# Two layers of multi-head cross-attention with prompt tokens, sixteen batches

A Trainium2 kernel in raw Bass, and a series of changes to it. Each change is traced through the code, then its result is given.

The kernel runs 32 units, sixteen batches in each of two layers, as a software pipeline over steps −4 to 33. At step `t` every engine walks its own list, and an entry `(name, d, k)` works on unit `t + d` if `present` admits it; `steps[t >= B]` picks the list. Queries and keys are split into three bf16 parts, which SP stacks by DMA into two-slot rings `qs` and `ks`; the negated row maxima are stacked behind them, so that the `st` matmul gives scores with the maximum already subtracted. TensorE writes into the eight banks of `ps`, where the stages in `FILLS` take shared banks in turn through `claim_bank`, which waits until the previous fill has been consumed. Everything between engines is ordered by semaphores, most of whose waits count units.

## The inputs

The reference program's inputs, by name, type and shape:

~~~text
x: float32 [16, 256, 160]
ctx_2048: float32 [16, 64, 256]
fside_S_0: float32 [256]
L0_xattn_W_q: float32 [160, 160]
L0_xattn_W_k: float32 [256, 160]
L0_xattn_W_v: float32 [256, 160]
L0_xattn_W_k_ip: float32 [256, 160]
L0_xattn_W_v_ip: float32 [256, 160]
L0_xattn_W_out: float32 [160, 160]
L0_xattn_b_out: float32 [160]
L1_xattn_Wq: float32 [160, 160]
L1_xattn_Wk: float32 [160, 256]
L1_xattn_Wv: float32 [160, 256]
L1_xattn_Wk_ip: float32 [160, 256]
L1_xattn_Wv_ip: float32 [160, 256]
L1_xattn_Wo: float32 [160, 160]
L1_xattn_bo: float32 [160]
~~~

## The kernel

This version passes the check below. Parts that the changes do not touch are left out, as marked.

~~~python
from contextlib import ExitStack
import numpy as np
import concourse.bass as bass
from concourse import mybir
F32 = mybir.dt.float32
BF16 = mybir.dt.bfloat16
ALU = mybir.AluOpType
ACT = mybir.ActivationFunctionType
AX_X = mybir.AxisListType.X
B, S, C, E, T = 16, 256, 160, 256, 64
H, D = 20, 8
N_IP = 4
PAIRS, R = H // 2, 2 * D
HC = C // 2
HP = PAIRS // 2
ROWS = B * S
NT = (T - N_IP, T)
M2 = (2 * NT[0], 2 * NT[1])
SCALE = float(D) ** -0.5
EPS2 = 1e-24
SEM_SCALE = 0.5
Q_PARTS = (0, 0, 0, 1, 1, 2)
K_PARTS = (0, 1, 2, 0, 1, 0)
KR = 16 * len(Q_PARTS)
KM = KR + 4
V_COLS, NUM0, SUM0, QUAD0, VW_COLS = 16, 16, 24, 26, 32
KE = 2
IP_ROW = 32
Z1 = IP_ROW + H * N_IP
STEPS_UNROLLED = 4
N_G = 2 * B
# ... lines 32 to 48 left out
    c[:, C_ONE:C_ONE + 128] = 1
    rows = np.zeros((2, 4, 128), np.float32)
    for layer in range(2):
        for part in range(2):
            for hh in range(2):
                rows[layer, 2 * part + hh, hh * NT[layer]:(hh + 1) * NT[layer]] = 1
    bf16 = mybir.dt.np(BF16)
    return c, rows.astype(bf16), np.eye(128).astype(bf16)
class At:
    def __init__(self, base, i=None):
        self.base, self.i = base, i
    def n(self, mul=1, add=0):
        v = self.base * mul + add
        return v if self.i is None else self.i * (STEPS_UNROLLED * mul) + v
    def block(self, mul=1, add=0):
        v = self.base // 2 * mul + add
        return v if self.i is None else self.i * (STEPS_UNROLLED // 2 * mul) + v
    def plus(self, k):
        return At(self.base + k, self.i)
    @property
    def layer(self):
        return self.base // B
def need(eng, sem, n):
    if not isinstance(n, int) or n > 0:
        eng.wait_ge(sem, n)
def fixed(eng, v):
    return v if isinstance(v, int) else eng.snap(v)
PE_STEP = [
    [("st", 0, 0), ("st", 0, 1), ("y", -2, 0), ("u", 0, 0), ("st", 0, 2), ("q", 3, 0), ("setup", 3, 0), ("u", 0, 1),
     ("sc", 1, 0), ("st", 0, 3), ("sc", 1, 1), ("u", 0, 2), ("pv", 0, 0), ("sc", 1, 2), ("st", 0, 4), ("quad", 0, 0),
     ("sc", 1, 3), ("u", 0, 3), ("sc", 1, 4), ("ot", -1, 0), ("u", 0, 4), ("pv", 0, 1), ("ot", -1, 1), ("keys1", 1, 0),
     ("vk", 1, 0), ("vw", -1, 0), ("mt", 1, 0), ("quad", 0, 1), ("zt", -1, 0), ("pv", 0, 2), ("quad", 0, 2)],
    [("st", 0, 0), ("st", 0, 1), ("sc", 1, 0), ("sc", 1, 1), ("ot", -1, 0), ("ot", -1, 1), ("st", 0, 2), ("sc", 1, 2),
     ("sc", 1, 3), ("st", 0, 3), ("vk", 1, 0), ("q", 3, 0), ("st", 0, 4), ("sc", 1, 4), ("pv", 0, 0), ("mt", 1, 0),
     ("y", -2, 0), ("vw", -1, 0), ("pv", 0, 1), ("zt", -1, 0), ("pv", 0, 2)]]
ACT_STEP = [
    [("exp", 0, 0), ("exp", 0, 1), ("qh", 3, 0), ("kh", 3, 0), ("exp", 0, 2), ("qm", 3, 0), ("exp", 0, 3), ("km", 3, 0),
     ("setup", 3, 0), ("iplen", 2, 0), ("exp", 0, 4), ("rsq", -1, 0), ("keys1", 1, 0), ("ipe", -1, 0), ("mtev", 1, 0),
     ("ztev", -1, 0), ("otev", 0, 0)],
    [("exp", 0, 0), ("exp", 0, 1), ("rsq", -1, 0), ("ipe", -1, 0), ("exp", 0, 2), ("kh", 3, 0), ("exp", 0, 3), ("qh", 3, 0),
     ("exp", 0, 4), ("qm", 3, 0), ("km", 3, 0), ("mtev", 1, 0), ("ztev", -1, 0), ("otev", 0, 0)]]
DVE_STEP = [
    [("ysb", -2, 0), ("w", 0, 0), ("qr", 3, 0), ("w", 0, 1), ("red", 1, 0), ("red", 1, 1), ("w", 0, 2), ("red", 1, 2),
     ("red", 1, 3), ("w", 0, 3), ("red", 1, 4), ("neg", 1, 0), ("on", -1, 0), ("w", 0, 4), ("on", -1, 1), ("vprep", 1, 0),
     ("ipa", -1, 0), ("wz", -1, 0), ("ipm", -1, 0), ("ipr", -1, 0)],
    [("red", 1, 0), ("red", 1, 1), ("on", -1, 0), ("on", -1, 1), ("ipa", -1, 0), ("red", 1, 2), ("red", 1, 3),
     ("ipm", -1, 0), ("vprep", 1, 0), ("qr", 3, 0), ("red", 1, 4), ("neg", 1, 0), ("ipr", -1, 0), ("ysb", -2, 0), ("wz", -1, 0)]]
POOL_STEP = [
    [("ql", 3, 0), ("kr", 3, 0), ("kl", 3, 0), ("iplen", 2, 0), ("vpb", -1, 0), ("ipb", -1, 0), ("ipd", -1, 0),
     ("ipz", -1, 0), ("kmask", 4, 0)],
    [("ipb", -1, 0), ("ipd", -1, 0), ("kr", 3, 0), ("vpb", -1, 0), ("ipz", -1, 0), ("ql", 3, 0), ("kl", 3, 0), ("kmask", 4, 0)]]
SP_STEP = [[("cwd", 2, 0), ("qd", 3, 0), ("mtd", 1, 0), ("kd", 3, 0), ("outd", -2, 0)],
           [("cwd", 2, 0), ("outd", -2, 0), ("mtd", 1, 0), ("qd", 3, 0), ("kd", 3, 0)]]
FILLS = ("q", "ot", "sc", "vk", "mt", "zt", "vw", "y")
SHARED_BANKS = ((0, 1), (0, 1, 4, 5))
LAYER0_ONLY = ("u", "quad", "vw", "w", "wz", "rsq", "ipe", "ipr", "ipa", "ipb", "ipm", "ipd", "vpb", "ipz")
LAYER1_ONLY = ("outd",)
BY_BLOCK = ("kh", "km", "kmask", "kr", "kl", "kd")
ONCE = ("setup", "iplen", "keys1")
FIRST_STEP, LAST_STEP = -4, N_G + 1
LOOPS = {3: 2, B + 2: 2}
def present(what, g):
    if not 0 <= g < N_G or (what in BY_BLOCK and g % 2) or (what == "qd" and g % 2 == 0) or (what in ONCE and g):
        return False
    return not ((what in LAYER0_ONLY and g >= B) or (what in LAYER1_ONLY and g < B))
def stages_of(steps, t):
    return [(w, d, k) for w, d, k in steps[t >= B] if present(w, t + d)]
def bank_users():
    order, plan, last, turn = [], {}, {}, 0
    for t in range(FIRST_STEP, LAST_STEP + 1):
        banks = SHARED_BANKS[t >= B]
        for w, d, k in stages_of(PE_STEP, t):
            if w in FILLS:
                bank, turn = banks[turn % len(banks)], turn + 1
            elif w == "u":
                bank = 4 + (t + d + k) % 2
            else:
                continue
            f = (w, t + d, k)
            order.append((t, f))
            plan[f] = bank, last.get(bank)
            last[bank] = f
    return order, plan
def xattn_kernel(nc, xT, ctxT, ctx0, ctx1, side, WQ, WK, WKIP, WV, WVIP, WO0, WREM, WOP, WO1, BO,
                 consts, ones_rows, ident16, outT):
    order, plan = bank_users()
    with ExitStack() as stack:
        def sb(name, shape, dt=F32):
            return stack.enter_context(nc.sbuf_tensor(name, shape, dt))
        def sem(name):
            return stack.enter_context(nc.semaphore(name))
        cst = sb("cst", [128, C_END])
        id16 = sb("id16", [128, 128], BF16)
        wq = [sb(f"wq{n}", [HC, 2, C]) for n in range(2)]
        wk = [sb(f"wk{n}", [128, KE, C]) for n in range(2)]
# ... lines 144 to 162 left out
        krem = sb("krem", [HC, 2, 2, 128])
        qs = sb("qs", [128, 2, PAIRS, 2 * S], BF16)
        ks = [sb(f"ks{n}", [128, 2, PAIRS, 2, 128], BF16) for n in range(2)]
        mx = sb("mx", [128, 2, PAIRS, 2])
        mc = sb("mc", [128, 2, 2, 2, PAIRS], BF16)
        mt = sb("mt", [4 * PAIRS, 2, S], BF16)
        ipraw = sb("ipraw", [128, 4, 2, PAIRS, 2 * N_IP])
        pt = sb("pt", [128, 2, PAIRS, S])
        wt = sb("wt", [M2[0], 2, PAIRS, S])
        vb = [sb(f"vb{n}", [M2[n], 2, PAIRS, VW_COLS]) for n in range(2)]
        sim8 = sb("sim8", [M2[0], 2, N_IP])
        gram = sb("gram", [M2[0], 2, M2[0]])
        cw = sb("cw", [128, 2, KE, M2[0] + T + C])
        cw1 = sb("cw1", [128, 2, KE, M2[1]])
        vpb = sb("vpb", [HC, 2, 2, Z1])
        wz = sb("wz", [Z1, 2, C])
        ots = sb("ots", [128, 3, S])
        rs = sb("rs", [128, 2, PAIRS, 2])
        stat = sb("stat", [128, 2, PAIRS, 12])
        z = sb("z", [128, 2, 2, C + H * N_IP])
        zt = sb("zt", [128, 2, S])
        e40 = sb("e40", [128, 8, 2 * H])
        e160 = sb("e160", [128, 3, 2 * H, N_IP])
        ps = stack.enter_context(nc.psum_tensor("ps", [128, 8, 512], F32))
# ... lines 187 to 196 left out
        cw_in = [sem(f"cw_in{n}") for n in range(2)]
        sc_ps, red_done, m_hi, m_lo, mt_ps, mt_sb = (
            sem(n) for n in ("sc_ps", "red_done", "m_hi", "m_lo", "mt_ps", "mt_sb"))
        st_ps, exp_done, u_ps, w_done, core_done = (sem(n) for n in ("st_ps", "exp_done", "u_ps", "w_done", "core_done"))
        vk_ps, v_made, sim_made, gram_made, simv_made = (
# ... lines 202 to 210 left out
        def stats(lo, hi):
            return stat[:, :, :, lo:hi].rearrange("p t a c -> p (t a) c")
        def by_head(ap):
            return ap.rearrange("p (a h) -> p a h", h=2)
        def consumed(f, a):
# ... lines 216 to 226 left out
            return {"mt": mt_sb, "zt": zt_sb, "vw": wz_made, "y": y_sb}[what], a.n(1, 1)
        def bank_of(what, a, k):
            return plan[what, a.base, k][0]
        def claim_bank(pe, what, a, k):
            if a.i is None:
                bank, before = plan[what, a.base, k]
                if before:
                    pe.wait_ge(*consumed(before, At(before[1])))
                return bank
            bank, before = plan[what, a.base + STEPS_UNROLLED, k]
            pe.wait_ge(*consumed(before, At(before[1] - STEPS_UNROLLED, a.i)))
            assert bank == plan[what, a.base, k][0]
            return bank
        def run(steps, stages, before_loop=None):
            def body(t):
                for what, d, k in stages_of(steps, t.base):
                    stages[what](t.plus(d), k)
# ... lines 244 to 259 left out
        def _(sp):
# ... lines 261 to 264 left out
            for n in range(2):
                for slot in range(2):
                    for b2 in range(2):
                        sp.dma_start(ks[n][KR:KM, slot, :, b2, :],
                                     ones_rows[n].unsqueeze(1).broadcast_to([4, PAIRS, 128])).then_inc(rows_in, 16)
            for n in range(2):
                sp.dma_start(cw[:, n, :, M2[0] + T:], WV[0]).then_inc(rest_in, 16)
            sp.dma_start(id16[:, :], ident16).then_inc(rest_in, 16)
            sp.dma_start(x[:, :, 2 * S:4 * S], xT[:, :, 2 * S:4 * S]).then_inc(x_in[1], 16)
            sp.dma_start(wk[1][:, :, :], WK[1]).then_inc(rest_in, 16)
# ... lines 275 to 283 left out
            def load_context(a, _):
                n = a.base % 2
                dst, src, first = ((cw[:, n, :, 0:M2[0] + T], ctx0, 0) if a.layer == 0
                                   else (cw1[:, n, :, :], ctx1, B))
                batch = fixed(sp, a.n(1, -first))
                need(sp, vk_ps, a.n(1, -1))
                sp.dma_start(dst, src[bass.ds(batch, 1)].rearrange("o p k t -> (o p) k t")).then_inc(cw_in[n], 16)
            def store(a, _):
                c = fixed(sp, a.n(S, -ROWS))
                sp.wait_ge(y_sb, a.n(1, 1))
                sp.dma_start(outT[:, :, bass.ds(c, S)], x[:, :, bass.ds(c, S)]).then_inc(out_done, 16)
            def stack_keys(a, _):
                sp.wait_ge(k_l, a.block(1, 1))
                slot = a.base // 2 % 2
                for j, part in enumerate(K_PARTS):
                    sp.dma_start(ks[a.layer][16 * j:16 * j + 16, slot, :, :, :], kp[:, part]).then_inc(k_stacked, 16)
            def stack_queries(a, _):
                sp.wait_ge(q_l, a.n(1, 1))
                slot = a.base // 2 % 2
                for j, part in enumerate(Q_PARTS):
                    sp.dma_start(qs[16 * j:16 * j + 16, slot, :, :], qp[:, part]).then_inc(q_stacked, 16)
            def stack_maxima(a, _):
                sp.wait_ge(mt_sb, a.n(1, 1))
                slot, b2 = a.base // 2 % 2, a.base % 2
                sp.dma_start(qs[KR:KM, slot, :, b2 * S:(b2 + 1) * S], mt[:, b2, :]).then_inc(m_stacked[b2], 16)
            run(SP_STEP, {"cwd": load_context, "outd": store, "kd": stack_keys, "qd": stack_queries,
                          "mtd": stack_maxima})(sp)
            sp.wait_ge(out_done, 16 * B)
        @block.tensor
        def _(pe):
            def accumulate(out, pairs_, sem_=None, **kw):
                for n, (l, r) in enumerate(pairs_):
                    last = nc.tensor.matmul(out, l, r, start=(n == 0), stop=(n == len(pairs_) - 1), **kw)
                if sem_ is not None:
                    last.then_inc(sem_, 1)
            def project_keys(layer, n):
                for half in range(2):
                    accumulate(ps[0:HC, 2 + 2 * half + n, :],
                               [(wk[layer][:, e, half * HC:(half + 1) * HC], ca[:, e, n * 512:(n + 1) * 512])
                                for e in range(KE)], setup_ps)
            ipc = ca[:, :, :].rearrange("p k (b t) -> p k b t", t=T)[:, :, :, T - N_IP:]
            def project_prompts(w, bank):
                for half in range(2):
                    accumulate(ps[0:HC, bank, half * 64:(half + 1) * 64],
                               [(w[:, e, half * HC:(half + 1) * HC], ipc[:, e]) for e in range(KE)], setup_ps)
# ... lines 329 to 332 left out
            project_prompts(wkip, 6)
            def setup(a, _):
                project_keys(0, 1)
                pe.wait_ge(kv_in[1], 16)
                project_prompts(wvip, 7)
                pe.wait_ge(w_in, 32)
                pe.wait_ge(sq_made, 1)
                accumulate(ps[0:128, 7, 128:192], [(cst[:, C_ONE:C_ONE + 128], ipsq[:, e, :]) for e in range(KE)],
                           setup_ps)
            def keys1(a, _):
                pe.wait_ge(setup_sb, 8)
                pe.wait_ge(rest_in, 16 * 12)
                for n in range(2):
                    project_keys(1, n)
            def q(a, _):
                half, lay = a.base % 2, a.layer
                if lay == 0:
                    if a.base == 0:
                        pe.wait_ge(w_in, 32)
                        pe.wait_ge(x_in[0], 16)
                    elif a.base == 2:
                        pe.wait_ge(x_in[1], 16)
                    elif a.base == 4:
                        pe.wait_ge(x_in[2], 16)
                else:
                    pe.wait_ge(y_sb, a.block(2, 2 - B))
                bank = claim_bank(pe, "q", a, 0)
                rows = bass.ds(a.block(2 * S, -lay * ROWS), 2 * S)
                accumulate(ps[0:HC, bank, :], [(wq[lay][:, h, half * HC:(half + 1) * HC], x[:, h, rows])
                                               for h in range(2)], q_ps)
            def sc(a, f):
                slot, b2 = a.base // 2 % 2, a.base % 2
                if f == 0:
                    pe.wait_ge(q_stacked, a.block(16 * len(Q_PARTS), 16 * len(Q_PARTS)))
                    pe.wait_ge(k_stacked, a.block(16 * len(K_PARTS), 16 * len(K_PARTS)))
                bank = claim_bank(pe, "sc", a, f)
                units = [(f // 2, 4 * (f % 2) + n) for n in range(4)] if f < 4 else [(n // 2, 8 + n % 2) for n in range(4)]
                for n, (tile, pair) in enumerate(units):
                    c = b2 * S + tile * 128
                    last = nc.tensor.matmul(ps[:, bank, n * 128:(n + 1) * 128], qs[0:KR, slot, pair, c:c + 128],
                                            ks[a.layer][0:KR, slot, pair, b2, :], start=True, stop=True)
                last.then_inc(sc_ps, 1)
            def mt_(a, _):
                pe.wait_ge(m_lo, a.n(1, 1))
                if a.base == 0:
                    pe.wait_ge(rest_in, 16 * 12)
                bank = claim_bank(pe, "mt", a, 0)
                for tile in range(2):
                    last = nc.tensor.matmul(ps[0:4 * PAIRS, bank, tile * 128:(tile + 1) * 128],
                                            mc[:, tile].rearrange("p a b c -> p (a b c)"), id16[:, :], start=True, stop=True)
                last.then_inc(mt_ps, 1)
            def st(a, c):
                slot, b2, m = a.base // 2 % 2, a.base % 2, M2[a.layer]
                if c == 0:
                    pe.wait_ge(m_stacked[b2], a.block(16, 16))
                    if a.base in (0, B):
                        pe.wait_ge(rows_in, 16 * 8)
                if a.base == 0 and c == 0:
                    pe.wait_ge(setup_sb, 12)
                need(pe, exp_done, a.n(5, c - 1))
                for n in range(2):
                    pair = 2 * c + n
                    last = nc.tensor.matmul(ps[0:m, 2 + (a.base + c) % 2, n * S:(n + 1) * S],
                                            ks[a.layer][0:KM, slot, pair, b2, 0:m],
                                            qs[0:KM, slot, pair, b2 * S:(b2 + 1) * S], start=True, stop=True)
                last.then_inc(st_ps, 1)
            def u(a, c):
                if c == 0:
                    pe.wait_ge(gram_made, a.n(1, 1))
                pe.wait_ge(exp_done, a.n(5, c + 1))
                need(pe, w_done, a.n(5, c - 1))
                nc.tensor.matmul(ps[0:M2[0], 4 + (a.base + c) % 2, :], gram[:, a.base % 2, :],
                                 pt[0:M2[0], a.base % 2, 2 * c:2 * c + 2, :].rearrange("p a b -> p (a b)"),
                                 start=True, stop=True).then_inc(u_ps, 1)
            def out_of(pair):
                j, grp = pair % 4, pair // 4
                return ps[32 * j:32 * j + VW_COLS, 6 + grp // 2, (grp % 2) * S:(grp % 2 + 1) * S]
            def group(grp):
                return range(4 * grp, min(4 * grp + 4, PAIRS))
            def pv(a, grp):
                if grp == 0:
                    need(pe, ot_sb, a.n(1, 0))
                    if a.base == 0:
                        pe.wait_ge(setup_sb, 12)
                    pe.wait_ge(v_made if a.layer else simv_made, a.n(1, 1))
                    if a.base in (0, B):
# ... lines 419 to 421 left out
                for pair in group(grp):
                    last = nc.tensor.matmul(out_of(pair), vb[a.layer][:, a.base % 2, pair, :],
                                            pt[0:m, a.base % 2, pair, :], start=(grp != 1),
                                            stop=(a.layer == 1), skip_group_check=True)
                if grp == 2 and a.layer == 1:
                    last.then_inc(core_done, 1)
            def quad(a, grp):
                pe.wait_ge(w_done, a.n(5, (2, 4, 5)[grp]))
                for pair in group(grp):
                    last = nc.tensor.matmul(out_of(pair), cst[0:M2[0], C_QSEL:C_QSEL + VW_COLS],
                                            wt[:, a.base % 2, pair, :], start=False, stop=True, skip_group_check=True)
                if grp == 2:
                    last.then_inc(core_done, 1)
            def vk(a, _):
                n = a.base % 2
                pe.wait_ge(cw_in[n], a.block(16, 16))
                if a.base in (0, B):
                    pe.wait_ge(rest_in, 16 * 12)
                bank = claim_bank(pe, "vk", a, 0)
                m = M2[a.layer]
                if a.layer == 0:
                    accumulate(ps[0:m, bank, 0:T + C], [(cw[:, n, e, 0:m], cw[:, n, e, m:m + T + C])
                                                        for e in range(KE)], vk_ps)
                else:
                    accumulate(ps[0:m, bank, 0:C], [(cw1[:, n, e, :], wv1[:, e, :]) for e in range(KE)], vk_ps)
            def vw(a, _):
                pe.wait_ge(vpb_made, a.n(1, 1))
                bank = claim_bank(pe, "vw", a, 0)
                accumulate(ps[0:Z1, bank, 0:C], [(vpb[:, a.base % 2, h, :], wop[:, h, :]) for h in range(2)], vw_ps)
            def ot(a, tile):
                pe.wait_ge(ot_sb, a.n(1, 1))
                bank = claim_bank(pe, "ot", a, tile)
                for grp in range(3):
                    p = 32 * len(group(grp))
                    last = nc.tensor.transpose(ps[:, bank, grp * 128:grp * 128 + p],
                                               ots[0:p, grp, tile * 128:(tile + 1) * 128], cst[0:p, C_ID:C_ID + p])
                last.then_inc(ot_ps, 1)
            def zt_(a, _):
                if a.layer == 0:
                    pe.wait_ge(ip_z, a.n(1, 1))
                pe.wait_ge(z_made, a.n(2, 2))
                bank = claim_bank(pe, "zt", a, 0)
                for tile in range(2):
                    for h, (lo, hi) in enumerate(((0, 128), (128, C + H * N_IP)) if a.layer == 0 else ((0, HC), (HC, C))):
                        last = nc.tensor.transpose(ps[0:hi - lo, bank, h * S + tile * 128:h * S + (tile + 1) * 128],
                                                   z[:, a.base % 2, tile, lo:hi], ident)
                last.then_inc(zt_ps, 1)
            def y(a, _):
                pe.wait_ge(zt_sb, a.n(1, 1))
                if a.layer == 0:
                    pe.wait_ge(wz_made, a.n(1, 1))
                bank = claim_bank(pe, "y", a, 0)
                for mh in range(2):
                    cols = slice(mh * HC, (mh + 1) * HC)
                    if a.layer == 0:
                        ops = [(wo0[:, cols], zt[:, 0, :]), (wz[:, a.base % 2, cols], zt[0:Z1, 1, :])]
                    else:
                        ops = [(wo1[:, h, cols], zt[0:HC, h, :]) for h in range(2)]
                    accumulate(ps[0:HC, bank, mh * S:(mh + 1) * S], ops, y_ps if mh else None)
            def settle(t):
                last = {plan[f][0]: f for step, f in order if step < t}
                for bank in SHARED_BANKS[t >= B]:
                    pe.wait_ge(*consumed(last[bank], At(last[bank][1])))
            run(PE_STEP, {"q": q, "sc": sc, "mt": mt_, "st": st, "u": u, "pv": pv, "quad": quad, "vk": vk, "vw": vw,
                          "ot": ot, "zt": zt_, "y": y, "setup": setup, "keys1": keys1}, settle)(pe)
        @block.scalar
        def _(act):
# ... lines 489 to 495 left out
            def keep_keys(layer, n, first):
                for half in range(2):
                    act.wait_ge(setup_ps, first + half)
                    nc.scalar.copy(kt[layer][:, half, 8 * n:8 * n + 8, 0:NT[layer]],
                                   ps[0:HC, 2 + 2 * half + n, :].rearrange("p (b t) -> p b t", t=T)[:, :, 0:NT[layer]]
                                   ).then_inc(setup_sb, 1)
            keep_keys(0, 0, 1)
            act.wait_ge(setup_ps, 4)
            for half in range(2):
                nc.scalar.copy(kt[0][:, half, :, T - N_IP:],
                               ps[0:HC, 6, half * 64:(half + 1) * 64].rearrange("p (b t) -> p b t", t=N_IP)).then_inc(setup_sb, 1)
            def setup(a, _):
                keep_keys(0, 1, 5)
                act.wait_ge(setup_ps, 9)
                nc.scalar.copy(vipt[:, :, :, :].rearrange("p h b t -> p (h b t)"), ps[0:HC, 7, 0:128]).then_inc(setup_sb, 1)
                nc.scalar.copy(inv[:, 0, :], ps[:, 7, 128:192]).then_inc(setup_sb, 1)
            def iplen(a, _):
                act.wait_ge(inv_step, 1)
                nc.scalar.activation(inv[:, 1, :], inv[:, 0, :], ACT.Ln).then_inc(act_chain, 1)
                act.wait_ge(act_chain, 1)
                nc.scalar.activation(inv[:, 1, :], inv[:, 1, :], ACT.Exp, scale=-0.5).then_inc(inv_step, 1)
            def keys1(a, _):
                for n in range(2):
                    keep_keys(1, n, 10 + 2 * n)
            def otev(a, _):
                act.wait_ge(core_done, a.n(1, 1))
                need(act, ot_ps, a.n(2, 0))
                nc.scalar.copy(ots[:, 0:2, :].rearrange("p a b -> p (a b)"), ps[:, 6, :])
                nc.scalar.copy(ots[0:64, 2, :], ps[0:64, 7, 0:S]).then_inc(ot_sb, 1)
            def qh(a, _):
                half = a.base % 2
                act.wait_ge(q_ps, a.n(1, 1))
                need(act, q_stacked, a.block(16 * len(Q_PARTS), 0))
                nc.scalar.copy(qp[:, 0, half, :], ps[0:HC, bank_of("q", a, 0), :]).then_inc(q_h, 1)
            def qm(a, _):
                act.wait_ge(q_r, a.n(1, 1))
                nc.scalar.copy(qp[:, 1, a.base % 2, :], qr[:, :]).then_inc(q_m, 1)
            def kh(a, _):
                act.wait_ge(k_mask, a.block(1, 1))
                need(act, k_stacked, a.block(16 * len(K_PARTS), 0))
                nc.scalar.copy(kp[:, 0, :, :, :].rearrange("p a b c -> p (a b c)"), kmk[:, :, :, :].rearrange("p a b c -> p (a b c)")).then_inc(k_h, 1)
            def km(a, _):
                act.wait_ge(k_r, a.block(1, 1))
                nc.scalar.copy(kp[:, 1, :, :, :].rearrange("p a b c -> p (a b c)"), krem[:, :, :, :].rearrange("p a b c -> p (a b c)")).then_inc(k_m, 1)
            def exp(a, c):
                m = M2[a.layer]
                act.wait_ge(st_ps, a.n(5, c + 1))
                if c == 0:
                    need(act, core_done, a.n(1, -1))
                nc.scalar.activation(pt[0:m, a.base % 2, 2 * c:2 * c + 2, :].rearrange("p a b -> p (a b)"),
                                     ps[0:m, 2 + (a.base + c) % 2, :], ACT.Exp, scale=SCALE).then_inc(exp_done, 1)
            def rsq(a, _):
                act.wait_ge(ip_q2, a.n(1, 1))
                nc.scalar.activation(e40[:, 2, :], e40[:, 1, :], ACT.Ln).then_inc(act_chain, 1)
                act.wait_ge(act_chain, a.n(1, 2))
                nc.scalar.activation(e40[:, 3, :], e40[:, 2, :], ACT.Exp, scale=-0.5).then_inc(ip_rsq, 1)
            def ipe(a, _):
                act.wait_ge(ip_less, a.n(1, 1))
                nc.scalar.activation(e160[:, 2, :, :], e160[:, 1, :, :], ACT.Exp).then_inc(ip_exp, 1)
            def mtev(a, _):
                act.wait_ge(mt_ps, a.n(1, 1))
                need(act, m_stacked[a.base % 2], a.block(16, 0))
                nc.scalar.copy(mt[:, a.base % 2, :], ps[0:4 * PAIRS, bank_of("mt", a, 0), 0:S]).then_inc(mt_sb, 1)
            def ztev(a, _):
                act.wait_ge(zt_ps, a.n(1, 1))
                need(act, y_ps, a.n(1, 0))
                bank = bank_of("zt", a, 0)
                if a.layer == 0:
                    nc.scalar.copy(zt[:, 0, :], ps[:, bank, 0:S])
                    nc.scalar.copy(zt[0:Z1, 1, :], ps[0:Z1, bank, S:2 * S]).then_inc(zt_sb, 1)
                else:
                    nc.scalar.copy(zt[0:HC, :, :], ps[0:HC, bank, :].rearrange("p (a b) -> p a b", a=2)).then_inc(zt_sb, 1)
            run(ACT_STEP, {"otev": otev, "qh": qh, "qm": qm, "kh": kh, "km": km, "exp": exp, "rsq": rsq, "ipe": ipe,
                           "mtev": mtev, "ztev": ztev, "setup": setup, "iplen": iplen, "keys1": keys1})(act)
        @block.vector
        def _(dve):
            for n in range(2):
                nc.vector.memset(vb[n][:, :, :, :], 0.0).then_inc(zeroed, 1)
            nc.vector.memset(vpb[:, :, :, 0:IP_ROW], 0.0).then_inc(zeroed, 1)
            dve.wait_ge(c_in[0], 32)
            dve.wait_ge(c_in[1], 16)
            ipc = ca[:, :, :].rearrange("p k (b t) -> p k b t", t=T)[:, :, :, T - N_IP:]
            for e in range(KE):
                last = nc.vector.tensor_tensor(ipsq[:, e, :].rearrange("p (b t) -> p b t", t=N_IP), ipc[:, e], ipc[:, e], ALU.mult)
            last.then_inc(sq_made, 1)
            dve.wait_ge(w_in, 32)
            dve.wait_ge(zeroed, 3)
            for n, col in ((0, C_MHH0), (1, C_MHH1)):
                for ring in range(2):
                    nc.vector.tensor_copy(vb[n][:, ring, :, SUM0:SUM0 + 2],
                                          cst[0:M2[n], col:col + 2].unsqueeze(1).broadcast_to([M2[n], PAIRS, 2])).then_inc(vsum, 1)
            def qr_(a, _):
                half = a.base % 2
                dve.wait_ge(q_h, a.n(1, 1))
                need(dve, q_l, a.n(1, 0))
                nc.vector.tensor_tensor(qr[:, :], ps[0:HC, bank_of("q", a, 0), :], qp[:, 0, half, :],
                                        ALU.subtract).then_inc(q_r, 1)
            def w(a, c):
                dve.wait_ge(u_ps, a.n(5, c + 1))
                if c == 0:
                    need(dve, core_done, a.n(1, -1))
                r = a.base % 2
                nc.vector.tensor_tensor(wt[:, r, 2 * c:2 * c + 2, :].rearrange("p a b -> p (a b)"),
                                        ps[0:M2[0], 4 + (a.base + c) % 2, :],
                                        pt[0:M2[0], r, 2 * c:2 * c + 2, :].rearrange("p a b -> p (a b)"),
                                        ALU.mult).then_inc(w_done, 1)
            def on(a, tile):
                dve.wait_ge(ot_ps, a.n(2, tile + 1))
                o = ps[:, bank_of("ot", a, tile), 0:PAIRS * VW_COLS].rearrange("p (a c) -> p a c", c=VW_COLS)
                if tile == 0:
                    need(dve, z_made, a.n(2, 0))
                nc.vector.reciprocal(rs[:, tile, :, :], o[:, :, SUM0:SUM0 + 2]).then_inc(r_made, 1)
                if a.layer == 0:
                    need(dve, ip_fused, a.n(1, 0))
                    nc.vector.tensor_copy(stat[:, tile, :, :], o[:, :, NUM0:NUM0 + 12]).then_inc(stat_made, 1)
                need(dve, zt_ps, a.n(1, -1))
                dve.wait_ge(r_made, a.n(2, tile + 1))
                nc.vector.tensor_tensor(z[:, a.base % 2, tile, 0:C].rearrange("p (a b c) -> p a b c", b=2, c=D),
                                        o[:, :, 0:R].rearrange("p a (b c) -> p a b c", c=D),
                                        rs[:, tile, :, :].unsqueeze(3).broadcast_to([128, PAIRS, 2, D]),
                                        ALU.mult).then_inc(z_made, 1)
            def red(a, f):
# ... lines 618 to 621 left out
                parts = [(f // 2, 4 * (f % 2), 4, 0)] if f < 4 else [(0, 8, 2, 0), (1, 8, 2, 256)]
                for tile, p0, np_, c0 in parts:
                    o = ps[:, bank_of("sc", a, f), c0:c0 + np_ * 128].rearrange("p (a c) -> p a c", c=128)
                    if a.layer == 0:
                        nc.vector.tensor_copy(ipraw[:, a.base % 4, tile, p0:p0 + np_, :], o[:, :, M2[0]:128])
                    nc.vector.tensor_reduce(mx[:, tile, p0:p0 + np_, :],
                                            o[:, :, 0:2 * nt].rearrange("p a (h t) -> p a h t", t=nt),
                                            AX_X, ALU.max).then_inc(red_done, 1)
            def neg(a, _):
                dve.wait_ge(red_done, a.n(6, 6))
                need(dve, mt_ps, a.n(1, 0))
                src = mx[:, :, :, :].rearrange("p t a h -> p t h a")
                nc.vector.tensor_scalar(mc[:, :, 0, :, :], src, -1.0, None, ALU.mult).then_inc(m_hi, 1)
                dve.wait_ge(m_hi, a.n(1, 1))
                for tile in range(2):
                    last = nc.vector.scalar_tensor_tensor(mc[:, tile, 1, :, :], src[:, tile], -1.0, mc[:, tile, 0, :, :],
                                                          ALU.mult, ALU.subtract)
                last.then_inc(m_lo, 1)
            def ipa(a, _):
                dve.wait_ge(stat_made, a.n(2, 2))
                need(dve, ip_fused, a.n(1, 0))
                nc.vector.scalar_tensor_tensor(by_head(e40[:, 0, :]), stats(8, 10), EPS2, stats(8, 10),
                                               ALU.mult, ALU.mult).then_inc(ip_least, 1)
                dve.wait_ge(ip_least, a.n(1, 1))
                nc.vector.tensor_tensor(by_head(e40[:, 1, :]), by_head(e40[:, 0, :]), stats(10, 12),
                                        ALU.max).then_inc(ip_q2, 1)
                dve.wait_ge(ip_q2, a.n(1, 1))
                nc.vector.tensor_scalar(e40[:, 0, :], e40[:, 1, :], -0.5, None, ALU.mult).then_inc(ip_half, 1)
            def ipm(a, _):
                dve.wait_ge(ip_fused, a.n(1, 1))
                nc.vector.tensor_reduce(e40[:, 7, :], e160[:, 0, :, :], AX_X, ALU.max).then_inc(ip_max, 1)
            def ipr(a, _):
                dve.wait_ge(ip_exp, a.n(1, 1))
                nc.vector.tensor_reduce(e40[:, 5, :], e160[:, 2, :, :], AX_X, ALU.add).then_inc(ip_sum, 1)
                dve.wait_ge(ip_sum, a.n(1, 1))
                nc.vector.reciprocal(e40[:, 6, :], e40[:, 5, :]).then_inc(ip_rec, 1)
            def vprep(a, _):
                m, r, lay = M2[a.layer], a.base % 2, a.layer
                dve.wait_ge(vk_ps, a.n(1, 1))
                need(dve, core_done, a.n(1, -1))
                o = ps[0:m, bank_of("vk", a, 0), :]
                mv, v0 = (C_MV1, 0) if lay else (C_MV0, T)
                nc.vector.tensor_tensor(vb[lay][:, r, :, 0:R], o[:, v0:v0 + C].rearrange("p (a c) -> p a c", c=R),
                                        cst[0:m, mv:mv + R].unsqueeze(1).broadcast_to([m, PAIRS, R]),
                                        ALU.mult).then_inc(v_made, 1)
                if lay:
# ... lines 668 to 679 left out
                nc.vector.tensor_copy(vb[0][:, r, :, NUM0:NUM0 + 8],
                                      sim8[:, :, :].rearrange("p a b -> p (a b)").unsqueeze(1).broadcast_to([m, PAIRS, 8])
                                      ).then_inc(simv_made, 1)
            def wz_(a, _):
                dve.wait_ge(vw_ps, a.n(1, 1))
                need(dve, y_ps, a.n(1, -1))
                nc.vector.tensor_tensor(wz[:, a.base % 2, :], ps[0:Z1, bank_of("vw", a, 0), 0:C], wrem[:, :],
                                        ALU.add).then_inc(wz_made, 1)
            def ysb(a, _):
                dve.wait_ge(y_ps, a.n(1, 1))
                bank = bank_of("y", a, 0)
                rows = bass.ds(a.n(S, -a.layer * ROWS), S)
                for mh in range(2):
                    last = nc.vector.scalar_tensor_tensor(x[:, mh, rows], ps[0:HC, bank, mh * S:(mh + 1) * S],
                                                          bo[:, a.layer, mh:mh + 1], x[:, mh, rows], ALU.add, ALU.add)
                last.then_inc(y_sb, 1)
# ... lines 696 to 698 left out
        def _(pool):
            tt = nc.gpsimd.tensor_tensor
            def iplen(a, _):
                pool.wait_ge(setup_sb, 8)
                nc.gpsimd.tensor_scalar(inv[:, 0, :], inv[:, 0, :], EPS2, None, ALU.max).then_inc(inv_step, 1)
# ... lines 704 to 717 left out
                last.then_inc(simw_made, 1)
            def kmask(a, _):
                lay, nt = a.layer, NT[a.layer]
                if a.base == 0:
# ... lines 722 to 740 left out
            def flat(ap):
                return ap.rearrange("p a b c -> p (a b c)")
            def kr(a, _):
                pool.wait_ge(k_h, a.block(1, 1))
                tt(flat(krem[:, :, :, :]), flat(kmk[:, :, :, :]), flat(kp[:, 0, :, :, :]), ALU.subtract).then_inc(k_r, 1)
            def kl(a, _):
                pool.wait_ge(k_m, a.block(1, 1))
                tt(flat(kp[:, 2, :, :, :]), flat(krem[:, :, :, :]), flat(kp[:, 1, :, :, :]), ALU.subtract).then_inc(k_l, 1)
            def ql(a, _):
                half = a.base % 2
                pool.wait_ge(q_m, a.n(1, 1))
                tt(qp[:, 2, half, :], qr[:, :], qp[:, 1, half, :], ALU.subtract).then_inc(q_l, 1)
            def linked(a, per, k, ins):
                ins.then_inc(pool_chain, 1)
                pool.wait_ge(pool_chain, a.n(per, k))
            IPC = 7
            def ipb(a, _):
                pool.wait_ge(ip_half, a.n(1, 1))
                pool.wait_ge(ip_rsq, a.n(1, 1))
# ... lines 760 to 771 left out
                tt(e160[:, 0, :, :], e160[:, 0, :, :], e160[:, 1, :, :], ALU.add).then_inc(ip_fused, 1)
            def ipd(a, _):
                pool.wait_ge(ip_max, a.n(1, 1))
                tt(e160[:, 1, :, :], e160[:, 0, :, :], e40[:, 7, :].unsqueeze(2).broadcast_to([128, 2 * H, N_IP]),
                   ALU.subtract).then_inc(ip_less, 1)
            def ipz(a, _):
                pool.wait_ge(ip_rec, a.n(1, 1))
                if a.base == 0:
# ... lines 780 to 790 left out
            def vpb_(a, _):
                if a.base == 0:
                    pool.wait_ge(zeroed, 3)
                need(pool, vw_ps, a.n(1, -1))
                for half in range(2):
                    last = tt(vpb[:, a.base % 2, half, IP_ROW:].rearrange("p (h n) -> p h n", n=N_IP),
                              vipt[:, half, bass.ds(a.n(), 1), :].broadcast_to([HC, H, N_IP]),
                              cst[0:HC, C_MVH + half * H:C_MVH + (half + 1) * H].unsqueeze(2).broadcast_to([HC, H, N_IP]),
                              ALU.mult)
                last.then_inc(vpb_made, 1)
            run(POOL_STEP, {"kmask": kmask, "kr": kr, "kl": kl, "ql": ql, "ipb": ipb, "ipd": ipd,
                            "ipz": ipz, "vpb": vpb_, "iplen": iplen})(pool)
def kernel(x, ctx_2048, fside_S_0, L0_xattn_W_q, L0_xattn_W_k, L0_xattn_W_v, L0_xattn_W_k_ip, L0_xattn_W_v_ip,
# ... lines 804 to 807 left out
    def tiles(w, p):
        w = np.asarray(w)
        return w.reshape(-1, p, w.shape[1]).transpose(1, 0, 2)
# ... lines 811 to 841 left out
    for name, a in data.items():
        a = np.ascontiguousarray(a)
        arrays["in_" + name] = a
        args[name] = nc.dram_tensor("in_" + name, a.shape, mybir.dt.from_np(a.dtype), kind="ExternalInput").ap()
    args["outT"] = nc.dram_tensor("out_T", (HC, 2, ROWS), F32, kind="ExternalOutput").ap()
# ... lines 847 to 850 left out
~~~

## The check

Each version is built for the chip and then run in the instruction-level simulator with its race detector on. The run must end, and the outputs must be finite and agree with the reference within bounds. A version can fail by a data race (a PSUM bank conflict among them), a semaphore race, a deadlock, NaN or inf, wrong values, a read of memory that it has not written, or a refusal by the build. The simulator fills memory that was never written with NaN and refuses most reads of bytes that still belong to an earlier tile.

## Change 1, to the kernel above

~~~diff
--- before.py
+++ after.py
@@ -94,10 +94,13 @@
     [("red", 1, 0), ("red", 1, 1), ("on", -1, 0), ("on", -1, 1), ("ipa", -1, 0), ("red", 1, 2), ("red", 1, 3),
      ("ipm", -1, 0), ("vprep", 1, 0), ("qr", 3, 0), ("red", 1, 4), ("neg", 1, 0), ("ipr", -1, 0), ("ysb", -2, 0), ("wz", -1, 0)]]
 POOL_STEP = [
-    [("ql", 3, 0), ("kr", 3, 0), ("kl", 3, 0), ("iplen", 2, 0), ("vpb", -1, 0), ("ipb", -1, 0), ("ipd", -1, 0),
-     ("ipz", -1, 0), ("kmask", 4, 0)],
+    [("iplen", 2, 0)],
+    [("kmask", 4, 0), ("ipb", -1, 0), ("kr", 3, 0), ("ipd", -1, 0), ("kl", 3, 0), ("vpb", -1, 0),
+     ("ipz", -1, 0), ("ql", 3, 0)],
     [("ipb", -1, 0), ("ipd", -1, 0), ("kr", 3, 0), ("vpb", -1, 0), ("ipz", -1, 0), ("ql", 3, 0), ("kl", 3, 0), ("kmask", 4, 0)]]
-SP_STEP = [[("cwd", 2, 0), ("qd", 3, 0), ("mtd", 1, 0), ("kd", 3, 0), ("outd", -2, 0)],
+SP_STEP = [
+    [("cwd", 2, 0), ("qd", 3, 0), ("mtd", 1, 0), ("kd", 3, 0)],
+    [("cwd", 2, 0), ("qd", 3, 0), ("mtd", 1, 0), ("kd", 3, 0), ("outd", -2, 0)],
            [("cwd", 2, 0), ("outd", -2, 0), ("mtd", 1, 0), ("qd", 3, 0), ("kd", 3, 0)]]
 FILLS = ("q", "ot", "sc", "vk", "mt", "zt", "vw", "y")
 SHARED_BANKS = ((0, 1), (0, 1, 4, 5))
~~~

The change gives `POOL_STEP` and `SP_STEP` a third list each, in front of or between the existing ones, and reorders some of their stages. Two things are to be checked: whether the `POOL_STEP` list that `steps[t >= B]` selects before step `B` contains every Pool stage whose semaphores other engines await, and whether the `SP_STEP` list selected from `B` on issues its DMAs in an order whose waits can all be met.

`steps[t >= B]` indexes with False or True, so only entries 0 and 1 are ever taken. For steps −4 to 15 Pool's list is `[("iplen", 2, 0)]`, a stage in `ONCE`, which runs at step −2. `kmask`, `kr`, `kl` and `ql` first appear at step 16. ScalarE reaches `kh` of base 0 at step −3 and waits with `act.wait_ge(k_mask, a.block(1, 1))`, a count of 1.

Pool's `iplen`, ahead of every `kmask`, waits for `setup_sb` at 8. ScalarE raises it four times before its steps; the other four are in `setup`, behind `kh` in step −3. So `kh` waits for `kmask`, `kmask` stands behind `iplen`, `iplen` waits for `setup`, and `setup` stands behind `kh`.

SP's entry 1 puts `outd` last. What SP issues in step `t` is awaited only later: `cwd` by `vk` and `mtd` by `st` of step `t + 1`, `qd` and `kd` by `sc` from step `t + 1`, on ScalarE `qd` by `qh`, `kd` by `kh` and `mtd` by `mtev`, also from step `t + 1`, and `outd` by the final wait. That order can be met; Pool's circle deadlocks.

Verdict: it deadlocks.

Result: the version deadlocked.

~~~text
DeadlockException: Deadlock detected!
simulate(): machine quiescent with 21 timeline(s) still parked — deadlock:
  core 0 I-3536: parked on SemWait { wait: SyncWait { sync_type: semaphore, id: 122, ant_name: Some("k_mask"), wait_mode: sem_ge_imm, wait_value: Some(1), wait_reg: None }, receive_overhead_ns: 8 }
  core 0 I-3538: parked on DeviceAcquire { device: Engine { engine: Activation, component: WAIT_STAGE }, role: OTHER, parts: DeviceParts { mask: 65535, mode: 0 } }
  core 0 I-3540: parked on DeviceAcquire { device: Engine { engine: Activation, component: WAIT_STAGE }, role: OTHER, parts: DeviceParts { mask: 65535, mode: 0 } }
  core 0 I-3542: parked on DeviceAcquire { device: Engine { engine: Activation, component: WAIT_STAGE }, role: OTHER, parts: DeviceParts { mask: 65535, mode: 0 } }
[cut]
~~~

## Change 2, to the kernel above

~~~diff
--- before.py
+++ after.py
@@ -97,7 +97,7 @@
     [("ql", 3, 0), ("kr", 3, 0), ("kl", 3, 0), ("iplen", 2, 0), ("vpb", -1, 0), ("ipb", -1, 0), ("ipd", -1, 0),
      ("ipz", -1, 0), ("kmask", 4, 0)],
     [("ipb", -1, 0), ("ipd", -1, 0), ("kr", 3, 0), ("vpb", -1, 0), ("ipz", -1, 0), ("ql", 3, 0), ("kl", 3, 0), ("kmask", 4, 0)]]
-SP_STEP = [[("cwd", 2, 0), ("qd", 3, 0), ("mtd", 1, 0), ("kd", 3, 0), ("outd", -2, 0)],
+SP_STEP = [[("cwd", 2, 0), ("qd", 3, 0), ("kd", 3, 0), ("mtd", 1, 0), ("outd", -2, 0)],
            [("cwd", 2, 0), ("outd", -2, 0), ("mtd", 1, 0), ("qd", 3, 0), ("kd", 3, 0)]]
 FILLS = ("q", "ot", "sc", "vk", "mt", "zt", "vw", "y")
 SHARED_BANKS = ((0, 1), (0, 1, 4, 5))
@@ -378,8 +378,8 @@
                     pe.wait_ge(rest_in, 16 * 12)
                 bank = claim_bank(pe, "mt", a, 0)
                 for tile in range(2):
-                    last = nc.tensor.matmul(ps[0:4 * PAIRS, bank, tile * 128:(tile + 1) * 128],
-                                            mc[:, tile].rearrange("p a b c -> p (a b c)"), id16[:, :], start=True, stop=True)
+                    last = nc.tensor.transpose(ps[0:4 * PAIRS, bank, tile * 64:(tile + 1) * 64].bitcast(BF16),
+                                               mc[:, tile].rearrange("p a b c -> p (a b c)"), id16[:, :])
                 last.then_inc(mt_ps, 1)
             def st(a, c):
                 slot, b2, m = a.base // 2 % 2, a.base % 2, M2[a.layer]
@@ -555,7 +555,7 @@
             def mtev(a, _):
                 act.wait_ge(mt_ps, a.n(1, 1))
                 need(act, m_stacked[a.base % 2], a.block(16, 0))
-                nc.scalar.copy(mt[:, a.base % 2, :], ps[0:4 * PAIRS, bank_of("mt", a, 0), 0:S]).then_inc(mt_sb, 1)
+                nc.scalar.copy(mt[:, a.base % 2, :], ps[0:4 * PAIRS, bank_of("mt", a, 0), 0:128].bitcast(BF16)).then_inc(mt_sb, 1)
             def ztev(a, _):
                 act.wait_ge(zt_ps, a.n(1, 1))
                 need(act, y_ps, a.n(1, 0))
~~~

The change puts `kd` ahead of `mtd` in the first list of `SP_STEP`, and makes `mt_` transpose `mc` into bf16 PSUM words that `mtev` reads back as bf16. Two things are to be checked: whether each bf16 element lands in `ps` where `mtev` reads it, and whether every `st` matmul reading a slot of `ks` has finished before `stack_keys` overwrites that slot.

`mc[:, tile]` is 128 by 40 in bf16. Each transpose writes 40 partitions of 128 bf16 elements: words 0–63 for tile 0, 64–127 for tile 1. The Trainium skill's PSUM page says such a transpose writes whole words, and every element keeps its address where the step is one and runs are even and start on 4 bytes. All of this holds, and `mtev` reads words `0:128` through the same bitcast, after `mt_ps`.

At step 1 `kd` has base 4, so it writes slot 4 // 2 % 2 = 0 of `ks[0]`. In the same step `st` of base 1, also slot 0, reads it for c = 0 to 4. `kd` waits only for `k_l` at 3, which follows `km` on ScalarE; there `km` comes after `("exp", 0, 3)` and before `("exp", 0, 4)`. That proves `st` through c = 3.

`st` with c = 4, reading pairs 8 and 9, has waited for `exp_done` at 8, and nothing links its end to `k_l`. The wait on `mt_sb`, raised after PE's `mt` and so after all five, now follows `kd`. The DMA races that read.

Verdict: it fails with a data race.

Result: the version failed with a data race.

~~~text
RaceCondition: Single-core race (core 0)
WRITE(ks0) without proper synchronization with prior op READ(ks0) which is PE instruction #147, but this WRITE is only synchronized with PE instructions through #133. The current op is SDMA packets on HWDGE queue of SP (qSPDynamicHW) engines 0,1,2,3,4,5,6,7,8,9,10,11,12,13,14,15 (#56 on engine 0).
Prior Instruction I-719 :  PE Matmult wait:S[exp_done]>=8 out=[dt.float32@ps_set+1536:[[4096, 120], [1, 256]]] in=[dt.bfloat16@qs_set+4352:[[10240, 100], [1, 256]], dt.bfloat16@ks0_set+2176:[[5120, 100], [1, 120]]] start_tensor_calc=True stop_tensor_calc=True tile_size=(128, 128) tile_position=(0, 0) 
[cut]
~~~

## Change 3, to the kernel above

~~~diff
--- before.py
+++ after.py
@@ -378,8 +378,8 @@
                     pe.wait_ge(rest_in, 16 * 12)
                 bank = claim_bank(pe, "mt", a, 0)
                 for tile in range(2):
-                    last = nc.tensor.matmul(ps[0:4 * PAIRS, bank, tile * 128:(tile + 1) * 128],
-                                            mc[:, tile].rearrange("p a b c -> p (a b c)"), id16[:, :], start=True, stop=True)
+                    last = nc.tensor.transpose(ps[0:4 * PAIRS, bank, tile * 64:(tile + 1) * 64].bitcast(BF16),
+                                               mc[:, tile].rearrange("p a b c -> p (a b c)"), id16[:, :])
                 last.then_inc(mt_ps, 1)
             def st(a, c):
                 slot, b2, m = a.base // 2 % 2, a.base % 2, M2[a.layer]
@@ -555,7 +555,7 @@
             def mtev(a, _):
                 act.wait_ge(mt_ps, a.n(1, 1))
                 need(act, m_stacked[a.base % 2], a.block(16, 0))
-                nc.scalar.copy(mt[:, a.base % 2, :], ps[0:4 * PAIRS, bank_of("mt", a, 0), 0:S]).then_inc(mt_sb, 1)
+                nc.scalar.copy(mt[:, a.base % 2, :], ps[0:4 * PAIRS, bank_of("mt", a, 0), 0:128].bitcast(BF16)).then_inc(mt_sb, 1)
             def ztev(a, _):
                 act.wait_ge(zt_ps, a.n(1, 1))
                 need(act, y_ps, a.n(1, 0))
~~~

The change replaces the identity matmuls in `mt_` by PE transposes that write bf16 into half as many words of `ps`, and `mtev` reads those words through a bf16 bitcast. Two things are to be checked: whether each transposed element of `mc` lands at the address from which `mtev` copies it into `mt`, and whether the bank's other fills stay right given what a transpose does to its written-bits.

Each transpose takes 128 by 40 bf16 values from `mc` and writes 128 bf16 elements per partition into 64 fp32 words: tile 0 in words 0–63, tile 1 in 64–127. By the Trainium skill's PSUM page a 2-byte transpose writes two elements as one word, and each lands at its own address where the step is one, the run even and its start on 4 bytes. These runs have 128 elements and start at bytes 0 and 256. `mtev` reads words `0:128` as 256 bf16 elements, the width `S` of `mt`, once `mt_ps` counts the second transpose.

The same page says this transpose clears the bank's written-bits and never accumulates. Cleared bits make a later matmul overwrite, which, where TensorE alone writes `ps` as here, hurts only a group still open. `claim_bank` waits until the bank's previous fill is consumed, and each fill issues all its matmuls in one stage, so none is open there. Groups kept open across stages, `pv` with `quad`, lie in banks 6 and 7. The next fill waits for `mt_sb`, after `mtev` has read.

Verdict: it passes the check.

Result: the version passed the check.

## Change 4, to the kernel above

~~~diff
--- before.py
+++ after.py
@@ -82,9 +82,9 @@
      ("sc", 1, 3), ("st", 0, 3), ("vk", 1, 0), ("q", 3, 0), ("st", 0, 4), ("sc", 1, 4), ("pv", 0, 0), ("mt", 1, 0),
      ("y", -2, 0), ("vw", -1, 0), ("pv", 0, 1), ("zt", -1, 0), ("pv", 0, 2)]]
 ACT_STEP = [
-    [("exp", 0, 0), ("exp", 0, 1), ("qh", 3, 0), ("kh", 3, 0), ("exp", 0, 2), ("qm", 3, 0), ("exp", 0, 3), ("km", 3, 0),
-     ("setup", 3, 0), ("iplen", 2, 0), ("exp", 0, 4), ("rsq", -1, 0), ("keys1", 1, 0), ("ipe", -1, 0), ("mtev", 1, 0),
-     ("ztev", -1, 0), ("otev", 0, 0)],
+    [("kh", 3, 0), ("km", 3, 0), ("qh", 3, 0), ("qm", 3, 0), ("setup", 2, 0), ("iplen", 2, 0), ("keys1", 2, 0), ("mtev", 1, 0)],
+    [("exp", 0, 0), ("exp", 0, 1), ("exp", 0, 2), ("kh", 3, 0), ("exp", 0, 3), ("rsq", -1, 0), ("exp", 0, 4),
+     ("km", 3, 0), ("ipe", -1, 0), ("qh", 3, 0), ("qm", 3, 0), ("mtev", 1, 0), ("ztev", -1, 0), ("otev", 0, 0)],
     [("exp", 0, 0), ("exp", 0, 1), ("rsq", -1, 0), ("ipe", -1, 0), ("exp", 0, 2), ("kh", 3, 0), ("exp", 0, 3), ("qh", 3, 0),
      ("exp", 0, 4), ("qm", 3, 0), ("km", 3, 0), ("mtev", 1, 0), ("ztev", -1, 0), ("otev", 0, 0)]]
 DVE_STEP = [
~~~

The change replaces the first list of `ACT_STEP` by two lists, making three, and moves `setup` and `keys1` to other step offsets. Two things are to be checked: whether the waits of `setup` and `keys1` on `setup_ps` can be met at their new places in ScalarE's order, and whether the list that `steps[t >= B]` selects before step `B` contains every ScalarE stage whose semaphores other engines await.

PE's `setup` at step −3 brings `setup_ps` to 9, so ScalarE's `setup`, now at step −2, can have its 5, 6 and 9. `keys1` at step −2 waits for 10, which PE issues at step −1 behind `sc` of base 0. There `sc` with f = 1 claims bank 0 from `q` of base 2, whose reader `qh` stands in ScalarE's step −1, behind `keys1`: a circle.

Entry 0 serves steps −4 to 15 and holds no `exp`, `ztev` or `otev`. At step 0 `st` with c = 2 waits for `exp_done` at 1, which ScalarE cannot raise before step 16.

Both faults lie behind an earlier one. At step −3 ScalarE's order is `kh`, `km`, `qh`, `qm`. `km` waits for `k_r` at 1, raised by Pool's `kr`. Pool's order there is `ql`, then `kr`, and `ql` waits for `q_m` at 1, raised by `qm`. So `km` waits for `kr`, `kr` stands behind `ql`, `ql` waits for `qm`, and `qm` stands behind `km`. DVE's `qr`, waiting for `q_h`, stops too.

Verdict: it deadlocks.

Result: the version deadlocked.

~~~text
DeadlockException: Deadlock detected!
simulate(): machine quiescent with 35 timeline(s) still parked — deadlock:
  core 0 I-3536: parked on SemWait { wait: SyncWait { sync_type: semaphore, id: 124, ant_name: Some("k_r"), wait_mode: sem_ge_imm, wait_value: Some(1), wait_reg: None }, receive_overhead_ns: 8 }
  core 0 I-3538: parked on DeviceAcquire { device: Engine { engine: Activation, component: WAIT_STAGE }, role: OTHER, parts: DeviceParts { mask: 65535, mode: 0 } }
  core 0 I-3540: parked on DeviceAcquire { device: Engine { engine: Activation, component: WAIT_STAGE }, role: OTHER, parts: DeviceParts { mask: 65535, mode: 0 } }
  core 0 I-3542: parked on DeviceAcquire { device: Engine { engine: Activation, component: WAIT_STAGE }, role: OTHER, parts: DeviceParts { mask: 65535, mode: 0 } }
[cut]
~~~
